# A change to a kernel

A Trainium2 kernel in Tile for eight cores. Each change is traced through the code before it is run; then its result is given, and at the end why.

## The inputs

From the reference program:

~~~python
kernel_name = 'mk_adaln_d1_jaxref_r8_88c12a'
_drawn_inputs = setup_float32
def setup_float32(seed: int=0):
    np.random.seed(seed)
    _w = jnp.asarray
    def _L0_attn_setup():
        import math
        import jax, jax.numpy as jnp
        import numpy as np
        B, T, D = (2, 256, 256)
        NH, NKV = (32, 8)
        HD = D // NH
        key = jax.random.key(0)
        kx, kq, kk, kv, ko = jax.random.split(key, 5)
        s = 1.0 / math.sqrt(D)
        return {'x': jax.random.normal(kx, (B, T, D), dtype=jnp.float32), 'wq': jax.random.normal(kq, (D, NH * HD), dtype=jnp.float32) * s, 'wk': jax.random.normal(kk, (D, NKV * HD), dtype=jnp.float32) * s, 'wv': jax.random.normal(kv, (D, NKV * HD), dtype=jnp.float32) * s, 'wo': jax.random.normal(ko, (NH * HD, D), dtype=jnp.float32) * s}
    _L0_attn_in = _L0_attn_setup()
    def _L0_ffn_setup():
        import jax, jax.numpy as jnp
        import numpy as np
        TOP_K = 4
        key = jax.random.key(0)
        ks = jax.random.split(key, 8)
        B, S, D, E, H, HS = (2, 256, 256, 16, 128, 512)
        scaled = lambda k, shape, fan: jax.random.normal(k, shape, jnp.float32) * fan ** (-0.5)
        return {'x': jax.random.normal(ks[0], (B, S, D), jnp.float32), 'w_router': scaled(ks[1], (D, E), D), 'we1': scaled(ks[2], (E, D, H), D), 'we3': scaled(ks[3], (E, D, H), D), 'we2': scaled(ks[4], (E, H, D), H), 'ws1': scaled(ks[5], (D, HS), D), 'ws3': scaled(ks[6], (D, HS), D), 'ws2': scaled(ks[7], (HS, D), HS)}
    _L0_ffn_in = _L0_ffn_setup()
    _L0_c = _w((lambda *s: np.random.randn(*s).astype(np.float32) * 0.05)(2, 256))
    _L0_wmod = _w((lambda *s: np.random.randn(*s).astype(np.float32) * 0.05)(256, 6 * 256) * 256 ** (-0.5))
    _d = {'L0_attn_x': _L0_attn_in['x'], 'L0_attn_wq': _L0_attn_in['wq'], 'L0_attn_wk': _L0_attn_in['wk'], 'L0_attn_wv': _L0_attn_in['wv'], 'L0_attn_wo': _L0_attn_in['wo'], 'L0_ffn_w_router': _L0_ffn_in['w_router'], 'L0_ffn_we1': _L0_ffn_in['we1'], 'L0_ffn_we3': _L0_ffn_in['we3'], 'L0_ffn_we2': _L0_ffn_in['we2'], 'L0_ffn_ws1': _L0_ffn_in['ws1'], 'L0_ffn_ws3': _L0_ffn_in['ws3'], 'L0_ffn_ws2': _L0_ffn_in['ws2'], 'L0_c': _L0_c, 'L0_wmod': _L0_wmod}
    _x0 = _d['L0_attn_x']
    _d['L0_attn_x'] = jax.random.normal(jax.random.fold_in(jax.random.key(0), 1), (2, 1024, 256), dtype=_x0.dtype)
    del _x0
    return _d
def setup_float32(seed=0):
    import zlib
    import numpy as np
    out = dict(_drawn_inputs(seed))
    spreads = {}
    factors = {}
    for name, (base, spread) in spreads.items():
        noise = np.random.default_rng([zlib.crc32(name.encode()), seed]).standard_normal(out[name].shape)
        drawn = base * np.exp(spread * noise) if base else spread * noise
        out[name] = jnp.asarray(drawn.astype(out[name].dtype))
    for name, factor in factors.items():
        out[name] = (out[name] * factor).astype(out[name].dtype)
    return out
def setup_inputs():
    return {k: jnp.asarray(v).astype(jnp.bfloat16) for k, v in setup_float32(0).items()}
~~~

## The kernel

This version passes the check below.

~~~python
import concourse.bass as bass
from concourse import mybir
from concourse.libnrt import (
    PhysicalAddress,
    get_dma_mask_from_physical,
    logical_to_physical_core_id,
)
BF = mybir.dt.bfloat16
F32 = mybir.dt.float32
ACT = mybir.ActivationFunctionType
ALU = mybir.AluOpType
AX = mybir.AxisListType
ENG = mybir.EngineType
ALL8 = ("core_a", "core_b", "hbm")
QUAD = ("core_b", "hbm")
EPS = 1e-5
LIMIT = 64.0
def input_shard_spec():
    return {
        "L0_attn_x": ("core_a", None, None),
        "L0_c": ("core_a", None),
        "L0_attn_wq": (None, QUAD),
        "L0_attn_wk": (None, QUAD),
        "L0_attn_wv": (None, QUAD),
    }
def core_plan(arm):
    me = arm.logical
    base = me - me % 8
    phys = [
        logical_to_physical_core_id(base + r, arm.node_id_4, trn_type="TRN2")
        for r in range(8)
    ]
    masks = [get_dma_mask_from_physical(phys[me % 8], p) for p in phys]
    return me % 8, phys, masks
def pick(mask, n, taken=0):
    free = [e for e in range(16) if (mask & ~taken) >> e & 1]
    assert len(free) >= n
    return sum(1 << e for e in free[:n])
CHUNKS = [[(0, 1, 2, 3)], [(4, 5, 6, 7)]]
def kernel(tc, ins, outs):
    nc = tc.nc
    x_d = ins["L0_attn_x"]
    out_d = outs[0]
    V, S, G, T, SY = nc.vector, nc.scalar, nc.gpsimd, nc.tensor, nc.sync
    n_of = [sum(32 * len(g) for g in c) for c in CHUNKS]
    where = {}
    for ci, c in enumerate(CHUNKS):
        off = 0
        for g in c:
            for qi in g:
                where[qi] = (ci, g, off)
            off += 32 * len(g)
    with (
        tc.sbuf_pool(name="const", bufs=1) as cp,
        tc.sbuf_pool(name="work", bufs=2) as wp,
        tc.tile_pool(name="dram", bufs=1, space=bass.MemoryType.DRAM) as dp,
        tc.psum_pool(name="ps_s", bufs=2) as ps_s,
        tc.psum_pool(name="ps_o", bufs=1) as ps_o,
        tc.psum_pool(name="ps_m", bufs=3) as ps_m,
    ):
        yall = [cp.tile([n, 4, 64], BF, name=f"yall{i}") for i, n in enumerate(n_of)]
        gath = [cp.tile([n, 8, 256], BF, name=f"gath{i}") for i, n in enumerate(n_of)]
        def mt(shape, dt, name):
            return ps_m.tile(shape, dt, name=name, tag="m")
        xsb = cp.tile([128, 8, 256], BF, name="xsb")
        xt = x_d[0].rearrange("(t p) d -> p t d", p=128)
        ccol = cp.tile([128, 2], BF, name="ccol")
        wqr = cp.tile([128, 2, 64], BF, name="wqr")
        wkr = cp.tile([128, 2, 16], BF, name="wkr")
        wv = cp.tile([128, 2, 16], BF, name="wv")
        wmods = [cp.tile([128, 2, 256 * m], BF, name=f"wmod{i}") for i, m in enumerate((2, 4))]
        wmv = ins["L0_wmod"].rearrange("(p k) c -> p k c", k=2)
        SY.dma_start(out=xsb[:, 0:2, :], in_=xt[:, 0:2, :])
        SY.dma_start(out=ccol[:], in_=ins["L0_c"].rearrange("o (p k) -> (o p) k", k=2))
        SY.dma_start(out=wmods[0][:], in_=wmv[:, :, 0:512])
        SY.dma_start(out=wqr[:], in_=ins["L0_attn_wq"].rearrange("(p k) c -> p k c", k=2))
        SY.dma_start(out=wkr[:], in_=ins["L0_attn_wk"].rearrange("(p k) c -> p k c", k=2))
        SY.dma_start(out=wv[:], in_=ins["L0_attn_wv"].rearrange("(p k) c -> p k c", k=2))
        SY.dma_start(out=xsb[:, 2:4, :], in_=xt[:, 2:4, :])
        SY.dma_start(out=xsb[:, 4:8, :], in_=xt[:, 4:8, :])
        pid = SY.partition_id()
        rq = pid % 4
        wo = cp.tile([128, 2, 256], BF, name="wo")
        wog = cp.tile([128, 2, 256], BF, name="wog")
        wr = cp.tile([128, 2, 16], BF, name="wr")
        w1 = cp.tile([128, 16, 2, 128], BF, name="w1")
        w3 = cp.tile([128, 16, 2, 128], BF, name="w3")
        w2 = cp.tile([128, 16, 256], BF, name="w2")
        s1 = cp.tile([128, 2, 512], BF, name="s1")
        s3 = cp.tile([128, 2, 512], BF, name="s3")
        s2 = cp.tile([128, 4, 256], BF, name="s2")
        SY.dma_start(out=wmods[1][:], in_=wmv[:, :, 512:1536])
        SY.dma_start(out=wo[:], in_=ins["L0_attn_wo"].rearrange("(p k) c -> p k c", k=2))
        SY.dma_start(out=wr[:], in_=ins["L0_ffn_w_router"].rearrange("(p k) c -> p k c", k=2))
        SY.dma_start(out=s1[:], in_=ins["L0_ffn_ws1"].rearrange("(p k) c -> p k c", k=2))
        SY.dma_start(out=s3[:], in_=ins["L0_ffn_ws3"].rearrange("(p k) c -> p k c", k=2))
        xres = []
        for ci, c in enumerate(CHUNKS):
            t = cp.tile([n_of[ci], 256], BF, name=f"xres{ci}")
            off = 0
            for g in c:
                L = 32 * len(g)
                xv = x_d[0, 128 * g[0] : 128 * g[0] + 4 * L, :].rearrange("(r i) d -> r i d", r=4)
                SY.dma_start(out=t[off : off + L, :], in_=xv[bass.ds(rq, 1), :, :].rearrange("o i d -> (o i) d"))
                off += L
            xres.append(t)
        SY.dma_start(out=w1[:], in_=ins["L0_ffn_we1"].rearrange("e (p k) h -> p e k h", k=2))
        SY.dma_start(out=w3[:], in_=ins["L0_ffn_we3"].rearrange("e (p k) h -> p e k h", k=2))
        SY.dma_start(out=s2[:], in_=ins["L0_ffn_ws2"].rearrange("(e p) d -> p e d", p=128))
        SY.dma_start(out=w2[:], in_=ins["L0_ffn_we2"].rearrange("e p d -> p e d"))
        identf = cp.tile([128, 128], F32, name="identf")
        ident = cp.tile([128, 128], BF, name="ident")
        idle = cp.tile([128, 512], BF, name="idle")
        mhalf = cp.tile([128, 2], F32, name="mhalf")
        wqp = cp.tile([128, 2, 2, 128], BF, name="wqp")
        wkp = cp.tile([128, 2, 128], BF, name="wkp")
        vaug = cp.tile([128, 8, 2, 32], BF, name="vaug")
        fold = cp.tile([128, 2, 9], BF, name="fold")
        msk = cp.tile([128, 2], F32, name="msk")
        low = cp.tile([128, 128], F32, name="low")
        def constants():
            V.memset(idle[:], 0.0)
            G.memset(identf[:], 1.0)
            G.affine_select(out=identf[:], in_=identf[:], pattern=[[-1, 128]], compare_op=ALU.is_equal, fill=0.0, base=0, channel_multiplier=1)
            V.memset(mhalf[:], -0.5)
            V.memset(wqp[:], 0.0)
            V.memset(wkp[:], 0.0)
            G.memset(vaug[:], 0.0)
            G.memset(vaug[:, :, :, 8:9], 1.0)
            G.memset(low[:], 0.0)
            G.affine_select(out=low[:], in_=low[:], pattern=[[-1, 128]], compare_op=ALU.is_ge, fill=-1.0e38, base=0, channel_multiplier=1)
            V.tensor_copy(ident[:], identf[:])
            iz = identf[:].rearrange("p (g t z) -> p t g z", g=2, t=2)
            for t in range(2):
                V.reduce_sum(msk[:, t : t + 1], iz[:, t], axis=AX.XY)
            iw = ident[:].rearrange("p (t g z) -> p t g z", g=2, z=32)
            V.tensor_tensor(fold[:], iw[:, 0, :, 0:9], iw[:, 1, :, 0:9], op=ALU.add)
        def pad_weights():
            for sg, z0 in ((1.0, 0), (-1.0, 16)):
                for kk in range(2):
                    V.tensor_scalar_mul(
                        wqp[:, kk].rearrange("p j (r z) -> p r j z", z=32)[:, :, :, z0 : z0 + 8],
                        wqr[:, kk, :].rearrange("p (r j d) -> p r j d", r=4, j=2), sg)
                    V.tensor_scalar_mul(
                        wkp[:, kk, :].rearrange("p (g t z) -> p g t z", g=2, t=2)[:, :, :, z0 : z0 + 8],
                        wkr[:, kk, :].rearrange("p (g d) -> p g d", g=2).unsqueeze(2).broadcast_to([128, 2, 2, 8]), sg)
                yield
        th_c = cp.tile([128, 2], F32, name="th_c")
        sc = cp.tile([128, 2], F32, name="sc")
        sch = cp.tile([128, 2], F32, name="sch")
        sc_hi = cp.tile([128, 2], BF, name="sc_hi")
        sc_lo = cp.tile([128, 2], BF, name="sc_lo")
        def silu_c():
            S.activation(th_c[:], ccol[:], ACT.Tanh, scale=0.5)
            V.scalar_tensor_tensor(sc[:], th_c[:], 1.0, ccol[:], op0=ALU.add, op1=ALU.mult)
            V.tensor_scalar_mul(sc_hi[:], sc[:], 0.5)
        def mod_part(sec):
            return wmods[0][:, :, 256 * sec : 256 * sec + 256] if sec < 2 else wmods[1][:, :, 256 * sec - 512 : 256 * sec - 256]
        def vecs(secs, name):
            mvp = mt([128, 4], F32, "mvp")
            for m, sec in enumerate(secs):
                wsec = mod_part(sec).rearrange("p k (c l) -> p k l c", l=2)
                for l in range(2):
                    for k in range(2):
                        T.matmul(mvp[:, 2 * m + l : 2 * m + l + 1], lhsT=wsec[:, k, l, :], rhs=sc_hi[:, k : k + 1], start=(k == 0), stop=(k == 1))
            mv = cp.tile([128, 4], F32, name=name)
            V.tensor_copy(mv[:, 0:2], mvp[:, 0:2])
            V.tensor_scalar_add(mv[:, 2:4], mvp[:, 2:4], 1.0)
            return mv
        schb = cp.tile([128, 2, 2, 128], BF, name="schb")
        def gate(sec, name):
            gp = mt([128, 256], F32, "gp")
            n = 0
            for part in range(2):
                for k in range(2):
                    T.matmul(gp[:], lhsT=schb[:, part, k, :], rhs=mod_part(sec)[:, k, :], start=(n == 0), stop=(n == 3))
                    n += 1
            mag = wp.tile([128, 256], F32, name="mag")
            sg = wp.tile([128, 256], F32, name="sg")
            o = cp.tile([128, 256], F32, name=name)
            S.activation(mag[:], gp[:], ACT.Abs, scale=2.0)
            V.tensor_scalar(sg[:], gp[:], 0.0, 0.5, op0=ALU.is_ge, op1=ALU.subtract)
            V.scalar_tensor_tensor(o[:], mag[:], 0.5, sg[:], op0=ALU.max, op1=ALU.mult)
            return o
        qt = cp.tile([128, 8, 2, 128], BF, name="qt")
        kt = cp.tile([128, 2, 1024], BF, name="kt")
        blocks = [(0,), (1,), (2, 3), (4, 5), (6, 7)]
        stq = cp.tile([128, 5], F32, name="stq")
        stk = cp.tile([128, 5], F32, name="stk")
        def pre(bi):
            tiles = blocks[bi]
            L = len(tiles)
            t0, n = tiles[0], 128 * L
            tok = slice(128 * t0, 128 * t0 + n)
            mvs = wp.tile([128, 2, 2], F32, name="mvs")
            sts = [wp.tile([128, 6], F32, name=f"st{i}") for i in range(L)]
            for i, t in enumerate(tiles):
                V.bn_stats(sts[i][:], xsb[:, t, :])
            for i in range(L):
                V.bn_aggr(mvs[:, i, :], sts[i][:])
            ve = wp.tile([128, 2], F32, name="ve")
            rstd = wp.tile([128, 2], F32, name="rstd")
            V.tensor_scalar_add(ve[:, :L], mvs[:, :L, 1], EPS)
            G.tensor_tensor(rstd[:, :L], ve[:, :L], mhalf[:, :L], op=ALU.pow)
            yield
            xn = wp.tile([128, 2, 256], BF, name="xn")
            for i, t in enumerate(tiles):
                V.tensor_scalar(xn[:, i, :], xsb[:, t, :], mvs[:, i, 0:1], rstd[:, i : i + 1], op0=ALU.subtract, op1=ALU.mult)
            yield
            hp = mt([128, 2, 256], BF, "hp")
            for i in range(L):
                xv = xn[:, i, :].rearrange("p (c k) -> p k c", k=2)
                for k in range(2):
                    T.transpose(hp[:, k, 128 * i : 128 * i + 128], xv[:, k, :], ident[:])
            ht = wp.tile([128, 2, 256], BF, name="ht")
            for k in range(2):
                if bi == 1:
                    S.activation(ht[:, k, :n], hp[:, k, :n], ACT.Identity, bias=mva[:, k : k + 1], scale=mva[:, 2 + k : 3 + k])
                else:
                    V.tensor_scalar(ht[:, k, :n], hp[:, k, :n], mva[:, 2 + k : 3 + k], mva[:, k : k + 1], op0=ALU.mult, op1=ALU.add)
            yield
            kp = mt([128, 512], F32, "kp")
            if bi > 2:
                spin(kp[:])
            for k in range(2):
                T.matmul(kp[:, :n], lhsT=wkp[:, k, :], rhs=ht[:, k, :n], start=(k == 0), stop=(k == 1))
            V.tensor_scalar(kt[:, 0, tok], kp[:, :n], msk[:, 0:1], -1.0e30, op0=ALU.mult, op1=ALU.max, accum_out=stk[:, bi : bi + 1])
            S.activation(kt[:, 1, tok], kp[:, :n], ACT.Copy, scale=msk[:, 1:2])
            qp = mt([128, 2, 256], F32, "qp")
            for j in range(2):
                for k in range(2):
                    T.matmul(qp[:, j, :n], lhsT=wqp[:, k, j, :], rhs=ht[:, k, :n], start=(k == 0), stop=(k == 1))
            V.tensor_scalar(qt[:, t0 : t0 + L].rearrange("p t j q -> p j t q"), qp[:, :, :n].rearrange("p j (t q) -> p j t q", q=128), 0.0, -1.0e30, op0=ALU.add, op1=ALU.max, accum_out=stq[:, bi : bi + 1])
            vp = mt([128, 2, 2, 8], F32, "vp")
            for i in range(L):
                for k in range(2):
                    T.matmul(vp[:, i, :, :], lhsT=ht[:, k, 128 * i : 128 * i + 128], rhs=wv[:, k, :], start=(k == 0), stop=(k == 1))
            V.tensor_copy(vaug[:, t0 : t0 + L, :, 0:8], vp[:, :L])
            yield
        scale = 0.5 * 8.0 ** -0.5
        def spin(out):
            T.matmul(out, lhsT=idle[:, :128], rhs=idle[:], start=True, stop=True)
        def scores(qi, c, fill, p=None):
            sp = ps_s.tile([128, 2, 512], F32, name="sp")
            if fill:
                spin(sp[:, 0, :])
            for t in range(2):
                for g in range(2):
                    T.matmul(
                        sp[:, g, 256 * t : 256 * t + 256].rearrange("p (j q) -> p j q", j=2), lhsT=kt[64 * g : 64 * g + 64, t, 128 * c : 128 * c + 128],
                        rhs=qt[64 * g : 64 * g + 64, qi, :, :], start=True, stop=True)
            if p is None:
                p = wp.tile([128, 2, 512], BF, name="p", bufs=6)
            S.activation(p[:], sp[:], ACT.Exp, scale=scale)
            if c == qi:
                pv = p[:].rearrange("p g (j q) -> p (g j) q", q=128)
                G.affine_select(out=pv, in_=pv, pattern=[[0, 8], [1, 128]], compare_op=ALU.is_ge, fill=0.0, base=0, channel_multiplier=-1)
            return p
        def keys(qi):
            return list(range(qi + 1)) if qi < 3 else [qi] + list(range(qi))
        def values(op, qi, c, p):
            i = keys(qi).index(c)
            for g in range(2):
                o = 32 * (2 * (i % 2) + g)
                T.matmul(
                    op[o : o + 32, :], lhsT=vaug[:, c, g, :], rhs=p[:, g, :],
                    start=(i < 2), stop=(i + 2 > qi), skip_group_check=True)
        ybuf = {}
        def finish_q(op, qi):
            rows = 128 if qi else 64
            osb = wp.tile([128, 512], BF, name="osb")
            V.tensor_copy(osb[:rows, :], op[:rows, :])
            return osb, rows
        def make_y(osb, rows, qi, again=False):
            tp = mt([128, 4, 2, 9], F32, "tp")
            for j in range(4):
                T.matmul(tp[:, j, :, :], lhsT=osb[:rows, 128 * j : 128 * j + 128], rhs=fold[:rows, :, :], start=True, stop=True)
            ci, grp, off = where[qi]
            i = grp.index(qi)
            if i == 0 and not again:
                ybuf[grp] = wp.tile([128, len(grp), 64], BF, name=f"y{grp[0]}", bufs=1)
            y = ybuf[grp]
            rec = wp.tile([128, 4, 2, 1], F32, name="rec")
            V.reciprocal(rec[:], tp[:, :, :, 8:9])
            yv = y[:, i, :].rearrange("p (g j d) -> p j g d", g=2, j=4)
            for g in range(2):
                V.tensor_tensor(yv[:, :, g, :], tp[:, :, g, 0:8], rec[:, :, g, :].broadcast_to([128, 4, 8]), op=ALU.mult)
            return i == len(grp) - 1
        unsafe = []
        def bound():
            mx = wp.tile([128, 2], F32, name="mx")
            V.reduce_max(mx[:, 0:1], stq[:], axis=AX.X)
            V.reduce_max(mx[:, 1:2], stk[:], axis=AX.X)
            yield
            bp = mt([1, 2, 128], F32, "bp")
            for i in range(2):
                T.matmul(bp[:, i, :], lhsT=mx[:, i : i + 1], rhs=identf[:], start=True, stop=True)
            am = wp.tile([1, 2, 4, 8], F32, name="am")
            bv = bp[:].rearrange("o i (r s z) -> o (i r) z s", r=4, s=2)[:, :, 0:8, :]
            V.reduce_max(am[:].rearrange("o i r d -> o (i r) d"), bv, axis=AX.X)
            pr = wp.tile([1, 2, 2, 8], F32, name="pr")
            av = am[:].rearrange("o i (g t) d -> o i g t d", t=2)
            V.tensor_tensor(pr[:], av[:, 0], av[:, 1, :, 0:1, :].broadcast_to([1, 2, 2, 8]), op=ALU.mult)
            sm4 = wp.tile([1, 4], F32, name="sm4")
            V.reduce_sum(sm4[:], pr[:].rearrange("o g t d -> o (g t) d"), axis=AX.X)
            flag = wp.tile([1, 4], mybir.dt.int32, name="flag")
            V.tensor_scalar(flag[:], sm4[:], LIMIT / (2 * scale), 0.0, op0=ALU.is_le, op1=ALU.is_equal)
            any_ = wp.tile([1, 1], mybir.dt.int32, name="any")
            V.reduce_max(any_[:], flag[:], axis=AX.X)
            unsafe.append(any_)
            yield
        def subtract_max():
            rm = wp.tile([128, 16, 128], BF, name="rm", bufs=1)
            mxs = wp.tile([128, 8, 2, 4, 2], F32, name="mxs", bufs=1)
            top = wp.tile([128, 8, 4, 2], F32, name="top", bufs=1)
            r8 = wp.tile([128, 2], F32, name="r8", bufs=1)
            V.memset(rm[:], 0.0)
            V.memset(mxs[:], -3.0e38)
            for qi in range(8):
                for lo in range(0, qi + 1, 4):
                    n = 128 * (min(lo + 4, qi + 1) - lo)
                    for i in range(4):
                        j, t = i // 2, i % 2
                        sp = ps_s.tile([128, 2, 512], F32, name="sp")
                        for g in range(2):
                            T.matmul(sp[:, g, :n], lhsT=qt[64 * g : 64 * g + 64, qi, j, :], rhs=kt[64 * g : 64 * g + 64, t, 128 * lo : 128 * lo + n], start=True, stop=True)
                        if lo + 4 > qi:
                            V.tensor_tensor(sp[:, :, n - 128 : n], sp[:, :, n - 128 : n], low[:].unsqueeze(1).broadcast_to([128, 2, 128]), op=ALU.add)
                        V.reduce_max(mxs[:, qi, lo // 4, i, :], sp[:, :, :n], axis=AX.X)
            V.tensor_tensor(top[:], mxs[:, :, 0], mxs[:, :, 1], op=ALU.max)
            rv = rm[:].rearrange("p (q j) (g t z) -> p g q j t z", j=2, g=2, t=2)
            for g in range(2):
                V.tensor_scalar_mul(rv[:, g, :, :, :, 8], top[:, :, :, g].rearrange("p q (j t) -> p q j t", j=2), -1.0)
            rp = ps_s.tile([128, 16, 128], BF, name="rp", tag="sp")
            for i in range(16):
                T.transpose(rp[:, i, :], rm[:, i, :], ident[:])
            qf = qt[:].rearrange("p q j n -> p (q j) n")
            V.tensor_tensor(qf, qf, rp[:], op=ALU.add)
            for t in range(2):
                V.reduce_sum(r8[:, t : t + 1], identf[:].rearrange("p (g t z) -> p t g z", g=2, t=2)[:, t, :, 8], axis=AX.X)
                V.tensor_scalar_add(kt[:, t, :], kt[:, t, :], r8[:, t : t + 1])
        def send_y(cc, sem, grp):
            ci, _, off = where[grp[0]]
            y = ybuf[grp]
            L = 32 * len(grp)
            for arm in tc.SwitchCoreId([ENG.Pool], n=256):
                rank, phys, masks = core_plan(arm)
                b4, s = rank - rank % 4, rank % 4
                taken, trs = 0, []
                for r in range(4):
                    m = pick(masks[b4 + r], 4, taken)
                    taken |= m
                    pa = PhysicalAddress.from_phys(phys[b4 + r])
                    lo = L * r % 128
                    trs.append(bass.RemoteDMATransfer(
                        dma_engine_mask=m,
                        srcs=[y[lo : lo + L, L * r // 128, :]],
                        dsts=[bass.Dst(yall[ci][off : off + L, s, :], rid=pa.rid, pnc=pa.pnc, write_sem=sem.sem)],
                    ))
                cc.remote_dma_fused(trs)
        dms = []
        def ffn(cc, ci):
            n = n_of[ci]
            last = ci == len(CHUNKS) - 1
            def warm(k):
                for _ in range(k if last else 0):
                    if not dms:
                        dms.append(ps_s.tile([128, 2, 512], F32, name="dm", tag="sp"))
                    spin(dms[0][:, 0, :])
            yield
            yield
            warm(1)
            cc.wait_inc(ysem[ci], 16 * len(CHUNKS[ci]), acquire=[yall[ci][:]])
            ytp = mt([128, 2, n], BF, "ytp")
            yv = yall[ci][:].rearrange("p s e -> p (s e)").rearrange("p (c k) -> p k c", k=2)
            for k in range(2):
                T.transpose(ytp[:, k, :], yv[:, k, :], ident[:n, :n])
            yt = wp.tile([128, 2, n], BF, name="yt")
            V.tensor_copy(yt[:], ytp[:])
            warm(1)
            yield
            ap = mt([n, 256], F32, "ap")
            for k in range(2):
                T.matmul(ap[:], lhsT=yt[:, k, :], rhs=wog[:, k, :], start=(k == 0), stop=False)
            T.matmul(ap[:], lhsT=ident[:n, :n], rhs=xres[ci][:], start=False, stop=True)
            warm(6)
            x1 = wp.tile([n, 256], F32, name="x1")
            st = wp.tile([n, 6], F32, name="st2")
            mv2 = wp.tile([n, 2], F32, name="mv2")
            V.bn_stats(st[:], ap[:])
            V.bn_aggr(mv2[:], st[:])
            ve = wp.tile([n, 1], F32, name="ve2")
            rstd = wp.tile([n, 1], F32, name="rstd2")
            V.tensor_scalar_add(ve[:], mv2[:, 1:2], EPS)
            G.tensor_tensor(rstd[:], ve[:], mhalf[:n, 0:1], op=ALU.pow)
            yield
            xn = wp.tile([n, 256], BF, name="xn2")
            V.tensor_scalar(xn[:], ap[:], mv2[:, 0:1], rstd[:], op0=ALU.subtract, op1=ALU.mult)
            yield
            if last:
                S.copy(x1[:], ap[:])
            else:
                V.tensor_copy(x1[:], ap[:])
                yield
            hp = mt([128, 2, n], BF, "hp2")
            xv = xn[:].rearrange("p (c k) -> p k c", k=2)
            for k in range(2):
                T.transpose(hp[:, k, :], xv[:, k, :], ident[:n, :n])
            ht = wp.tile([128, 2, n], BF, name="ht2")
            for k in range(2):
                V.tensor_scalar(ht[:, k, :], hp[:, k, :], mvb[:, 2 + k : 3 + k], mvb[:, k : k + 1], op0=ALU.mult, op1=ALU.add)
            warm(2)
            yield "hold"
            lp = mt([n, 16], F32, "lp")
            for k in range(2):
                T.matmul(lp[:], lhsT=ht[:, k, :], rhs=wr[:, k, :], start=(k == 0), stop=(k == 1))
            cbs = wp.tile([128, 16, n], BF, name="cbs")
            m = 256 // n
            groups = [list(range(e, e + m)) for e in list(range(16, 20, m)) + list(range(0, 16, m))]
            if last:
                groups = [list(range(e, e + w)) for e, w in ((16, 4), (0, 4), (4, 2), (6, 2), (8, 4), (12, 2), (14, 2))]
            gg = wp.tile([128, 20, n], BF, name="gg")
            cw = wp.tile([n, 16], BF, name="cw")
            def router():
                lg = wp.tile([n, 16], F32, name="lg")
                V.tensor_copy(lg[:], lp[:])
                m8 = wp.tile([n, 8], F32, name="m8")
                V.max(m8[:], lg[:])
                nm = wp.tile([n, 1], F32, name="nm")
                V.tensor_scalar_mul(nm[:], m8[:, 0:1], -1.0)
                ex = wp.tile([n, 16], F32, name="ex")
                S.activation(ex[:], lg[:], ACT.Exp, bias=nm[:])
                em = wp.tile([n, 16], F32, name="em")
                sm = wp.tile([n, 1], F32, name="sm")
                V.scalar_tensor_tensor(em[:], lg[:], m8[:, 3:4], ex[:], op0=ALU.is_ge, op1=ALU.mult, accum_out=sm[:])
                rs = wp.tile([n, 1], F32, name="rs")
                V.reciprocal(rs[:], sm[:])
                V.tensor_scalar(cw[:], em[:], rs[:], 0.8 if last else 0.4, op0=ALU.mult, op1=ALU.mult)
            def spread():
                if last:
                    for h in range(4):
                        cb = ps_o.tile([128, 4, n], F32, name="cb", tag="op") if h == 3 else mt([128, 4, n], F32, "cb")
                        for e in range(4):
                            T.matmul(cb[:, e, :], lhsT=cw[:, 4 * h + e : 4 * h + e + 1].broadcast_to([n, 128]), rhs=ident[:n, :n], start=True, stop=True)
                        if h:
                            S.copy(cbs[:, 4 * h : 4 * h + 4, :], cb[:])
                        else:
                            V.tensor_copy(cbs[:, 4 * h : 4 * h + 4, :], cb[:])
                    return
                cp_ = mt([16, n], BF, "cwp")
                T.transpose(cp_[:], cw[:], ident[:n, :n])
                cwt = wp.tile([16, n], BF, name="cwt")
                V.tensor_copy(cwt[:], cp_[:])
                cd = dp.tile([16, n], BF, name=f"cd{ci}")
                SY.dma_start(out=cd[:], in_=cwt[:])
                SY.dma_start(out=cbs[:], in_=cd[:].partition_broadcast(128))
            def products(grp):
                ab = ps_s.tile([128, 2, 512], F32, name="abl", tag="sp") if len(grp) > 2 else mt([128, 2, 256], F32, "ab")
                for x, (we, ws) in enumerate(((w1, s1), (w3, s3))):
                    for i, e in enumerate(grp):
                        for k in range(2):
                            lw = we[:, e, k, :] if e < 16 else ws[:, k, 128 * (e - 16) : 128 * (e - 16) + 128]
                            T.matmul(ab[:, x, i * n : i * n + n], lhsT=lw, rhs=ht[:, k, :], start=(k == 0), stop=(k == 1))
                return ab
            def gated(grp, ab, part=2):
                w = len(grp) * n
                go = gg[:, grp[0] : grp[-1] + 1, :].rearrange("p e n -> p (e n)")
                if last:
                    if part != 1:
                        sls[grp[0]] = wp.tile([128, 512], F32, name="sl", bufs=3)
                        S.activation(sls[grp[0]][:, :w], ab[:, 0, :w], ACT.Silu)
                    if part == 0:
                        return
                    sl = sls[grp[0]]
                    if grp[0] >= 16:
                        V.scalar_tensor_tensor(go, sl[:, :w], 0.2, ab[:, 1, :w], op0=ALU.mult, op1=ALU.mult)
                    else:
                        V.tensor_tensor(go, sl[:, :w], ab[:, 1, :w], op=ALU.mult)
                    return
                th = wp.tile([128, 256], F32, name="th", bufs=3)
                S.activation(th[:], ab[:, 0, :], ACT.Tanh, scale=0.5)
                u = wp.tile([128, 256], F32, name="u", bufs=3)
                V.scalar_tensor_tensor(u[:], th[:], 1.0, ab[:, 0, :], op0=ALU.add, op1=ALU.mult)
                if grp[0] >= 16:
                    V.scalar_tensor_tensor(go, u[:], 0.1, ab[:, 1, :], op0=ALU.mult, op1=ALU.mult)
                else:
                    V.tensor_tensor(go, u[:], ab[:, 1, :], op=ALU.mult)
            def weigh(e0, e1):
                V.tensor_tensor(gg[:, e0:e1, :], gg[:, e0:e1, :], cbs[:, e0:e1, :], op=ALU.mult)
            order = list(range(16, 20)) + list(range(16))
            xo = wp.tile([n, 256], BF, name="xo")
            acc = None
            done = [0]
            sls = {}
            def combine(count):
                for e in order[done[0] : done[0] + count]:
                    rw = w2[:, e, :] if e < 16 else s2[:, e - 16, :]
                    T.matmul(acc[:], lhsT=gg[:, e, :], rhs=rw, start=(e == order[0]), stop=(e == order[-1]))
                done[0] += count
            def gated_weights(i):
                w = w2[:, 2 * i : 2 * i + 2, :] if i < 8 else s2[:, 2 * i - 16 : 2 * i - 14, :]
                G.tensor_tensor(w, w, gb[:].unsqueeze(1).broadcast_to([128, 2, 256]), op=ALU.mult)
            for gi in range(0 if last else len(groups)):
                ab = products(groups[gi])
                if gi == 0:
                    router()
                gated_weights(gi)
                yield "gate"
                gated(groups[gi], ab)
                if gi == 1:
                    spread()
                if m * (gi + 1) in (12, 20):
                    weigh(m * (gi + 1) - 12, m * (gi + 1) - 4)
                yield
            if last:
                router()
                abs_ = [products(groups[0])]
                gated(groups[0], abs_[0], 0)
                abs_.append(products(groups[1]))
                gated(groups[1], abs_[1], 0)
                spread()
                gated(groups[0], abs_[0], 1)
                abs_.append(products(groups[2]))
                acc = ps_o.tile([n, 256], F32, name="moe", tag="op")
                for gi in range(1, len(groups)):
                    gated(groups[gi], abs_[gi], 1 if gi == 1 else 2)
                    weigh(groups[gi][0], groups[gi][-1] + 1)
                    if gi + 2 < len(groups):
                        abs_.append(products(groups[gi + 2]))
                    if gi > 1:
                        combine(len(groups[gi - 2]))
            if acc is None:
                yield "late"
                acc = ps_s.tile([n, 256], F32, name="moe", tag="sp")
                combine(8)
                yield
                combine(12)
                yield
            combine(20 - done[0])
            V.tensor_tensor(xo[:], acc[:], x1[:], op=ALU.add)
            send_out(cc, osem[ci], ci, xo)
            store(cc, osem[ci], ci)
        def send_out(cc, sem, ci, xo):
            for arm in tc.SwitchCoreId([ENG.Pool], n=256):
                rank, phys, masks = core_plan(arm)
                pa = PhysicalAddress.from_phys(phys[0])
                cc.remote_dma_fused([bass.RemoteDMATransfer(
                    dma_engine_mask=pick(masks[0], 8),
                    srcs=[xo[:]],
                    dsts=[bass.Dst(gath[ci][:, rank, :], rid=pa.rid, pnc=pa.pnc, write_sem=sem.sem)],
                )])
        def store(cc, sem, ci):
            for arm in tc.SwitchCoreId([ENG.Pool, ENG.SP], n=256):
                rank, phys, masks = core_plan(arm)
                if rank == 0:
                    cc.wait_inc(sem, 64, acquire=[gath[ci][:]])
                    off = 0
                    for g in CHUNKS[ci]:
                        L = 32 * len(g)
                        for b in range(2):
                            ov = out_d[b, 128 * g[0] : 128 * g[0] + 4 * L, :].rearrange("(s i) d -> i s d", s=4)
                            SY.dma_start(out=ov, in_=gath[ci][off : off + L, 4 * b : 4 * b + 4, :])
                        off += L
        with tc.collective(
            replica_groups=[list(range(8))],
            shared_outs=[t[:] for t in yall + gath],
            sems=2 * len(CHUNKS),
        ) as cc:
            ysem, osem = cc.sems[: len(CHUNKS)], cc.sems[len(CHUNKS) :]
            pres = [pre(bi) for bi in range(len(blocks))]
            with tc.manual_schedule(engines={ENG.PE, ENG.Activation, ENG.DVE, ENG.Pool}):
                constants()
                next(pres[0])
                dm = mt([128, 512], F32, "dm")
                for _ in range(8):
                    spin(dm[:])
                pads = pad_weights()
                silu_c()
                next(pres[1])
                next(pres[0])
                next(pads)
                next(pads)
                mva = vecs((0, 1), "mva")
                next(pres[0])
                next(pres[1])
                next(pres[0])
                next(pres[1])
                next(pres[2])
                def prep():
                    nonlocal ga, gb, mvb
                    next(pres[1])
                    yield
                    next(pres[2])
                    next(pres[3])
                    next(pres[2])
                    V.tensor_scalar_mul(sch[:], sc[:], 0.5)
                    V.tensor_copy(schb[:, 0, :, :], sc_hi[:].unsqueeze(2).broadcast_to([128, 2, 128]))
                    V.tensor_tensor(sc_lo[:], sch[:], sc_hi[:], op=ALU.subtract)
                    yield
                    V.tensor_copy(schb[:, 1, :, :], sc_lo[:].unsqueeze(2).broadcast_to([128, 2, 128]))
                    next(pres[2])
                    next(pres[3])
                    yield
                    next(pres[4])
                    next(pres[3])
                    yield
                    next(pres[3])
                    next(pres[4])
                    yield
                    next(pres[4])
                    yield
                    next(pres[4])
                    yield
                    hooks[8] = bound()
                    next(hooks[8])
                    yield
                    yield
                    assert not [qi for qi, _, _ in pend if qi > 3]
                    spins(2)
                    flag = nc.values_load(unsafe[0][0:1, 0:1], engines=(ENG.PE, ENG.DVE))
                    with tc.If(flag == 0, preferred_fallthrough_block=False) as safe:
                        pass
                    with safe.Else():
                        subtract_max()
                    yield
                    ga = gate(2, "ga")
                    mvb = vecs((3, 4), "mvb")
                    yield
                    prep_busy[0] = False
                    yield
                    V.tensor_tensor(wog[:], wo[:], ga[:].unsqueeze(1).broadcast_to([128, 2, 256]), op=ALU.mult)
                    yield
                    gb = gate(5, "gb")
                ga = gb = mvb = None
                bg = [prep()]
                units = [(qi, c) for qi in range(8) for c in keys(qi)]
                ops, hooks = {}, {}
                pend, todo = [], []
                def flush():
                    qi = pend[0][0]
                    batch = [w for w in pend if w[0] == qi][:2]
                    if len(batch) < 2 and batch[0][1] != keys(qi)[-1]:
                        return
                    del pend[: len(batch)]
                    for _, c, p in batch:
                        if c == keys(qi)[0]:
                            ops[qi] = ps_o.tile([128, 512], F32, name="op")
                        values(ops[qi], qi, c, p)
                    if c == keys(qi)[-1]:
                        todo.append((qi, finish_q(ops[qi], qi)))
                def again():
                    flag = nc.values_load(unsafe[0][0:1, 0:1], engines=(ENG.PE, ENG.Activation, ENG.DVE, ENG.Pool))
                    with tc.If(flag == 0, preferred_fallthrough_block=False) as safe:
                        pass
                    with safe.Else():
                        for qi in range(4):
                            op = ps_o.tile([128, 512], F32, name="op")
                            for c in keys(qi):
                                pg = wp.tile([128, 2, 512], BF, name="pg")
                                values(op, qi, c, scores(qi, c, False, pg))
                            make_y(*finish_q(op, qi), qi, again=True)
                def after():
                    while todo:
                        qi, (osb, rows) = todo.pop(0)
                        if make_y(osb, rows, qi):
                            ci, grp, off = where[qi]
                            if ci == 0:
                                spins(2)
                                again()
                            send_y(cc, ysem[ci], grp)
                            if grp == CHUNKS[ci][-1]:
                                bg.append(ffn(cc, ci))
                gating = [False]
                def spins(k):
                    if k:
                        ds = mt([128, 512], F32, "ds")
                        for _ in range(k):
                            spin(ds[:])
                held, late, prep_busy = [], [], [True]
                def background():
                    for b in bg[:2]:
                        if b is not bg[0] and b in held:
                            continue
                        step = next(b, "end")
                        gating[0] = step == "gate"
                        if step == "end":
                            bg.remove(b)
                        elif step == "hold":
                            held.append(b)
                        elif step == "late":
                            bg.remove(b)
                            late.append(b)
                def attend(qi, c):
                    if gating[0]:
                        background()
                    p = scores(qi, c, False)
                    early = not prep_busy[0]
                    if early:
                        background()
                    if units.index((qi, c)) in hooks:
                        next(hooks[units.index((qi, c))])
                    if (qi, c) != units[11]:
                        after()
                    if len(pend) >= 2:
                        flush()
                    pend.append((qi, c, p))
                    if not early:
                        background()
                for qi, c in units[:3]:
                    attend(qi, c)
            with tc.manual_schedule(engines={ENG.PE, ENG.Activation, ENG.Pool}):
                for qi, c in units[3:]:
                    attend(qi, c)
                while bg:
                    background()
                while pend:
                    flush()
                    if not pend:
                        next(late[0])
                    after()
                next(late[0])
                for _ in range(4):
                    next(bg[0])
                next(late[0], None)
                while bg:
                    background()
~~~

## The check

Each version is built for the chip and then run in the instruction-level simulator with its race detector on. The run must end, and the outputs must be finite and agree with the reference within bounds. A version can fail by a data race, a semaphore race, a deadlock, NaN or inf, wrong values, a read of memory that it has not written, or a refusal by the build. The simulator fills memory that was never written with NaN and refuses most reads of bytes that still belong to an earlier tile. Tile gives a tile its slot at its first write; tiles of one tag take their slots in the order in which the code first writes them, while other ready work may be reordered; a deadlock over slots is found when the kernel is built. The race detector takes semaphore waits and drains, with what follows from them, as order. Queue order serves between TensorE's matmuls and transposes, except in the row-tile case below; on another engine it does not order a compute instruction's write after an earlier compute instruction's read, whatever the distance. It also counts as data races, when nothing orders them, two engines on one PSUM bank and 32-partition quadrant, reads included; two matmuls from different row tiles of one tiling mode into one bank and quadrant; and two Pool instructions in which different Q7 cores both read or both write the same 16 partitions, the cores being counted from each operand's start partition. A wait on an engine's compute instruction covers its earlier compute instructions. Most reads of SBUF or PSUM bytes last written under another tensor's name are refused, padding included.

## Change 1, to the kernel above

~~~diff
--- before.py
+++ after.py
@@ -111,7 +111,6 @@
         identf = cp.tile([128, 128], F32, name="identf")
         ident = cp.tile([128, 128], BF, name="ident")
         idle = cp.tile([128, 512], BF, name="idle")
-        mhalf = cp.tile([128, 2], F32, name="mhalf")
         wqp = cp.tile([128, 2, 2, 128], BF, name="wqp")
         wkp = cp.tile([128, 2, 128], BF, name="wkp")
         vaug = cp.tile([128, 8, 2, 32], BF, name="vaug")
@@ -122,7 +121,6 @@
             V.memset(idle[:], 0.0)
             G.memset(identf[:], 1.0)
             G.affine_select(out=identf[:], in_=identf[:], pattern=[[-1, 128]], compare_op=ALU.is_equal, fill=0.0, base=0, channel_multiplier=1)
-            V.memset(mhalf[:], -0.5)
             V.memset(wqp[:], 0.0)
             V.memset(wkp[:], 0.0)
             G.memset(vaug[:], 0.0)
@@ -198,10 +196,8 @@
                 V.bn_stats(sts[i][:], xsb[:, t, :])
             for i in range(L):
                 V.bn_aggr(mvs[:, i, :], sts[i][:])
-            ve = wp.tile([128, 2], F32, name="ve")
             rstd = wp.tile([128, 2], F32, name="rstd")
-            V.tensor_scalar_add(ve[:, :L], mvs[:, :L, 1], EPS)
-            G.tensor_tensor(rstd[:, :L], ve[:, :L], mhalf[:, :L], op=ALU.pow)
+            G.tensor_scalar(rstd[:, :L], mvs[:, :L, 1], EPS, -0.5, op0=ALU.add, op1=ALU.pow)
             yield
             xn = wp.tile([128, 2, 256], BF, name="xn")
             for i, t in enumerate(tiles):
@@ -269,7 +265,7 @@
         def finish_q(op, qi):
             rows = 128 if qi else 64
             osb = wp.tile([128, 512], BF, name="osb")
-            V.tensor_copy(osb[:rows, :], op[:rows, :])
+            (S.copy if qi == 7 else V.tensor_copy)(osb[:rows, :], op[:rows, :])
             return osb, rows
         def make_y(osb, rows, qi, again=False):
             tp = mt([128, 4, 2, 9], F32, "tp")
@@ -389,10 +385,8 @@
             mv2 = wp.tile([n, 2], F32, name="mv2")
             V.bn_stats(st[:], ap[:])
             V.bn_aggr(mv2[:], st[:])
-            ve = wp.tile([n, 1], F32, name="ve2")
             rstd = wp.tile([n, 1], F32, name="rstd2")
-            V.tensor_scalar_add(ve[:], mv2[:, 1:2], EPS)
-            G.tensor_tensor(rstd[:], ve[:], mhalf[:n, 0:1], op=ALU.pow)
+            G.tensor_scalar(rstd[:], mv2[:, 1:2], EPS, -0.5, op0=ALU.add, op1=ALU.pow)
             yield
             xn = wp.tile([n, 256], BF, name="xn2")
             V.tensor_scalar(xn[:], ap[:], mv2[:, 0:1], rstd[:], op0=ALU.subtract, op1=ALU.mult)
~~~

### Trace

1. Hunks in order.
 - `mhalf` allocation removed: [128,2] F32 in pool `const`.
 - `V.memset(mhalf[:], -0.5)` removed from `constants()`.
 - `pre`: tag `ve` and its DVE add go. One Pool `tensor_scalar` reads `mvs[:, :L, 1]` and writes `rstd[:, :L]`.
 - `finish_q`: for `qi == 7`, the copy of `op` (PSUM, tag `op`) to `osb` moves from VectorE to ScalarE.
 - `ffn`: tag `ve2` and its add go. One Pool `tensor_scalar` reads `mv2[:, 1:2]` and writes `rstd2`.

2. Does a use of a removed name survive? `mhalf` was read by the two `G.tensor_tensor(... op=ALU.pow)` lines only, and both are replaced. `ve` in `pre` and `ve` in `ffn` fed only those lines. No name dangles, and SBUF use only falls.

3. Arithmetic of the new instruction: `EPS, -0.5, op0=ALU.add, op1=ALU.pow` gives (var + 1e-5)^(-0.5). The old pair computed the same with `mhalf` holding -0.5. Operand order matters for pow: the running value is the base and the immediate the exponent, just as the stream order of `subtract` then `mult` on the `xn` line puts the tensor first. The value agrees, and the variance plus EPS is positive.

4. Is the operand legal on Pool? `mvs` and `mv2` are `wp` tiles, hence SBUF; the Trainium skill's PSUM page bars GpSimd only from PSUM. `ap` is PSUM, but Pool reads only its statistics. Shapes: L=1 for blocks 0 and 1 gives [128,1]; L=2 for blocks 2 to 4 gives [128,2] with step 2 floats, 8 bytes, inside the row. Output `rstd[:, :L]` matches. Pow already ran on Pool as a two-tensor operation; the Trainium skill does not say which two-op immediate pairs Pool accepts, so a small residue of doubt stays.

5. Who writes the bytes read? `V.bn_aggr(mvs[:, i, :], sts[i][:])` runs for every i < L, each writing mean and variance. With L=1 only `mvs[:, 0, 1]` is read. In `ffn`, `V.bn_aggr(mv2[:], st[:])` fills both columns. Nothing unwritten is read.

6. Could DVE refill an `mvs` slot while Pool still reads it? Two slots: block 0 slot 0, block 1 slot 1, block 2 slot 0. Pool is now an accessor of `mvs`, so its read joins the release that block 2's `bn_aggr` needs. Does that release stand before block 2 in code order? The calls run: block 0 step 1, block 1 step 1, block 0 step 2 (`xn`), then later block 1 step 2, then `next(pres[2])`. Block 0's last `mvs` readers precede it. For block 4, block 2's `xn` step was called in the `next(pres[2])` after `next(pres[3])`'s predecessor, well before `next(pres[4])`; slots turn without a cycle.

7. Q7 cores: every Pool operand here starts at partition 0 and spans 128 partitions (`n` = 32·4 = 128), so core k keeps partitions 16k to 16k+15 in all of them. The new read and the next `affine_select` share one core mapping. `rstd` goes to DVE, a cross-engine dependency that the framework gives a semaphore.

8. `finish_q` at qi 7: `op` is [128,512] F32, one bank. `values` puts i%2 and g into quadrants 0, 32, 64, 96; eight keys fill all four, so `rows` = 128 is written. ScalarE may read PSUM and write bf16 SBUF; `osb` is SBUF, so the 4-byte PSUM write rule is not met. Copy is a filler function present in every table set.

9. Can ScalarE's fixed order now deadlock? The copy waits for the matmuls of (7,5) and (7,6). Those need `p` tiles whose Exp was issued in `attend`, earlier on ScalarE. The final pair is flushed under `while pend`, after `while bg: background()` has emptied the list, so all Tanh work of the first `ffn` is already ahead. Its `combine` steps are PE work after `"late"`, and `next(late[0])` follows the flush in code. PE instructions before the matmuls therefore depend on no ScalarE instruction after the copy.

10. Slots and bank around it: `osb` has 2 slots; qi 7 reuses that of qi 5 (the `again()` copies come earlier), whose reader is the `make_y` matmul, drained by `after()` long before. `op` has one slot; its next users, `cb` at h == 3 and `moe`, come later in the code, and the ScalarE read now counts in their release. PE writing that bank therefore waits for the copy. Neighbours on ScalarE, earlier Exps and the later `Silu` and `S.copy`, touch other tiles.

11. In `again()`, qi runs 0 to 3, so the VectorE branch stays and the engine list of the `If` (DVE included) still covers it.

12. No fault emerges. The riskiest new access is ScalarE's read of `op` for qi 7, closed by `values(ops[qi], qi, c, p)` standing before `finish_q` and by tracked release of tag `op`. The leftover risk is a builder objection to the Pool `add`/`pow` pair. The forecast is a pass.

Verdict before the run: it passes the check (chance of passing: 89 in 100).

### Result

The version was refused by the build.

~~~text
AssertionError: tensor_scalar on nc.gpsimd: op0=add and op1=pow must each be one of bypass, add, subtract, mult, max, min, is_equal, is_gt, is_ge, is_le, is_lt, the Pool engine's TENSOR_SCALAR op set (neuron-cc: NCC_IXCG966 "Instruction engine check failed (Pool)"; a bit-vector op pair is a Vector-engine-only form there, NCC_IBIR766). not_equal and the bit-vector ops run on nc.vector.tensor_scalar; divide, pow, mod and abs_max on neither engine's tensor_scalar
~~~

## Why change 1 failed

Another version passed the same check. Against the failing version:

~~~diff
--- before.py
+++ after.py
@@ -111,6 +111,7 @@
         identf = cp.tile([128, 128], F32, name="identf")
         ident = cp.tile([128, 128], BF, name="ident")
         idle = cp.tile([128, 512], BF, name="idle")
+        mhalf = cp.tile([128, 2], F32, name="mhalf")
         wqp = cp.tile([128, 2, 2, 128], BF, name="wqp")
         wkp = cp.tile([128, 2, 128], BF, name="wkp")
         vaug = cp.tile([128, 8, 2, 32], BF, name="vaug")
@@ -121,6 +122,7 @@
             V.memset(idle[:], 0.0)
             G.memset(identf[:], 1.0)
             G.affine_select(out=identf[:], in_=identf[:], pattern=[[-1, 128]], compare_op=ALU.is_equal, fill=0.0, base=0, channel_multiplier=1)
+            V.memset(mhalf[:], -0.5)
             V.memset(wqp[:], 0.0)
             V.memset(wkp[:], 0.0)
             G.memset(vaug[:], 0.0)
@@ -196,8 +198,10 @@
                 V.bn_stats(sts[i][:], xsb[:, t, :])
             for i in range(L):
                 V.bn_aggr(mvs[:, i, :], sts[i][:])
+            ve = wp.tile([128, 2], F32, name="ve")
             rstd = wp.tile([128, 2], F32, name="rstd")
-            G.tensor_scalar(rstd[:, :L], mvs[:, :L, 1], EPS, -0.5, op0=ALU.add, op1=ALU.pow)
+            V.tensor_scalar_add(ve[:, :L], mvs[:, :L, 1], EPS)
+            G.tensor_tensor(rstd[:, :L], ve[:, :L], mhalf[:, :L], op=ALU.pow)
             yield
             xn = wp.tile([128, 2, 256], BF, name="xn")
             for i, t in enumerate(tiles):
@@ -385,8 +389,10 @@
             mv2 = wp.tile([n, 2], F32, name="mv2")
             V.bn_stats(st[:], ap[:])
             V.bn_aggr(mv2[:], st[:])
+            ve = wp.tile([n, 1], F32, name="ve2")
             rstd = wp.tile([n, 1], F32, name="rstd2")
-            G.tensor_scalar(rstd[:], mv2[:, 1:2], EPS, -0.5, op0=ALU.add, op1=ALU.pow)
+            V.tensor_scalar_add(ve[:], mv2[:, 1:2], EPS)
+            G.tensor_tensor(rstd[:], ve[:], mhalf[:n, 0:1], op=ALU.pow)
             yield
             xn = wp.tile([n, 256], BF, name="xn2")
             V.tensor_scalar(xn[:], ap[:], mv2[:, 0:1], rstd[:], op0=ALU.subtract, op1=ALU.mult)
~~~

The build stops on a Pool `tensor_scalar` with `op0=ALU.add, op1=ALU.pow`, the form of `G.tensor_scalar(rstd[:, :L], mvs[:, :L, 1], EPS, -0.5, op0=ALU.add, op1=ALU.pow)` in `pre`. The rule comes from the message: in a Pool `tensor_scalar`, `op0` and `op1` must each belong to a closed list (bypass, add, subtract, mult, max, min and five compares). `add` is in the list, `pow` is not, so the pair is rejected. The message adds that `pow` is on neither engine's `tensor_scalar`, so VectorE would not take this form either.

The message does not say which call site raised. The one in `pre` is likely, since `next(pres[0])` runs right after `constants()`; the line in `ffn` that writes `rstd2` has the same op pair and would be refused too (not run).

The repair brings back `mhalf`, its memset, `ve` and `ve2`. The add goes to `V.tensor_scalar_add`, and the power to `G.tensor_tensor(... op=ALU.pow)`, a different instruction whose use of `pow` the build accepts in the passing version. That removes the illegal instruction rather than silencing a check. The ScalarE copy for `qi == 7` stays in the passing version and has no part in the fault.

On a chip. The build refuses this version, so no program exists and nothing reaches a chip.

The trace in hindsight. Step 4 went wrong. It noted "Pow already ran on Pool as a two-tensor operation" and left the two-op immediate form as "a small residue of doubt"; step 12 then forecast a pass over it. Legality of `pow` in `tensor_tensor` was allowed to stand in for legality in `tensor_scalar`, though these are separate instructions with separate op sets. The printed code gave a warning: every `pow` used a tensor of constants, `mhalf`, while `add`, `mult`, `max` and compares took immediates in VectorE's `tensor_scalar` and `scalar_tensor_tensor` forms; no `tensor_scalar` ran on Pool at all. A whole tile holding -0.5 is what an author keeps when no immediate form exists. No printed skill page lists the op set, so the warning was a hint, not a proof.

Step 6 has muddled wording: block 2's `xn` runs in the `next(pres[2])` just before `next(pres[3])` in `prep`, and the `next(pres[2])` after it makes the transposes and `ht`; its conclusion holds. Step 3's arithmetic is right but could not matter once the instruction was refused. Steps 8 to 10 are consistent with the passing version, which keeps that copy.

To carry over. When a change folds a two-tensor operation into `tensor_scalar` with immediates, check each ALU op against that instruction's own op set on that engine; `pow` running in Pool's `tensor_tensor` does not make it legal in `tensor_scalar`.
